# Four-round graph neural network over sorted edges, mean and max aggregation

A Trainium2 kernel in raw Bass, and a series of changes to it. Each change is traced through the code, then its result is given.

Four rounds each gather source rows from a DRAM table into an eight-slot ring, `rows`, by gpsimd's indirect DMAs, 391 groups of four columns per round. Tensor multiplies the rows by one-hot matrices that vector builds: rounds 0 and 1 sum segments directly, while rounds 2 and 3 first run a segmented maximum on vector. The windows are collected in `comp`, then a node phase of 14 chunks transposes them and spreads them to nodes with the one-hots in `spread_c`, which gpsimd and vector share. Scalar copies between PSUM and SBUF and applies activations, and sync moves tables, features and output. Named semaphores with counts per group, chunk and slot order all engines, since the one-hot buffers and the node-phase buffers share one arena and PSUM banks are reused.

## The inputs

The reference program's inputs, by name, type and shape:

~~~text
x: float32 [12500, 96]
src: int32 [200000]
dst: int32 [200000]
edge_attr_32: float32 [200000, 32]
L1_gnn_W1_msg: float32 [96, 96]
L1_gnn_W1_edge: float32 [32, 96]
L1_gnn_W1_root: float32 [96, 96]
L1_gnn_b1: float32 [96]
L1_gnn_W2_msg: float32 [96, 96]
L1_gnn_W2_edge: float32 [32, 96]
L1_gnn_W2_root: float32 [96, 96]
L1_gnn_b2: float32 [96]
~~~

## The kernel

This version passes the check below.

~~~python
from contextlib import ExitStack
import numpy as np
import concourse.bass as bass
from concourse import mybir
F32 = mybir.dt.float32
BF16 = mybir.dt.bfloat16
I32 = mybir.dt.int32
U32 = mybir.dt.uint32
ALU = mybir.AluOpType
ACT = mybir.ActivationFunctionType
AXIS = mybir.AxisListType
P = 128
N, D = 12500, 96
E, DE = 200000, 32
GRP = 4
GROUPS = -(-E // (P * GRP))
COLS = GROUPS * GRP
SLOTS = P * COLS
RING = 8
UNIT = 4
HOTS = 4
SCANS = 4
SWEEPS = -(-GROUPS // RING)
LAST = GROUPS - (SWEEPS - 1) * RING
W = GRP * P
TILES = -(-N // P)
LEFT = N - (TILES - 1) * P
CHUNK = 7
CHUNKS = TILES // CHUNK
NPAD = P * TILES
X = D + 2
WIDE = NPAD + P
BIG = float(np.finfo(np.float32).max)
EPS = 1e-5
SLOPE = 0.01
ROUNDS = 4
ARENA = 10112
BANK = 512
PREP_START = 3
PREP_ALL = 13
PREP_MAX = 17
assert CHUNK * CHUNKS == TILES and CHUNKS % 2 == 0 and RING == 2 * UNIT and UNIT < LAST < RING
assert 6 * COLS <= TILES * D and N < NPAD
def known(q):
    return isinstance(q, int)
def after(q, n):
    return q >= n if known(q) else True
def pipeline(engine, body, lag):
    first = 2 + lag + (2 + lag) % 2
    pairs = (CHUNKS - first - 1) // 2
    for k in range(first):
        body(k, k % 2)
    with engine.Fori(0, pairs) as i:
        for s in range(2):
            body(i * 2 + (first + s), s)
    for k in range(first + 2 * pairs, CHUNKS + lag):
        body(k, k % 2)
def has(k, lag):
    return 0 <= k - lag < CHUNKS if known(k) else True
def gnn(nc, x, srcs, cur, prev, nxt, cur_r, prev_r, eat, wm1, we1, wr1, b1, wm2, we2, wr2, b2, out):
    with ExitStack() as ctx:
        def sb(name, shape, dt=F32):
            return ctx.enter_context(nc.sbuf_tensor(name, shape, dt))
        def sem(name):
            return ctx.enter_context(nc.semaphore(name))
        def sems(name, of, slots=0):
            one = (lambda n: [sem(f"{n}_slot{s}") for s in range(slots)]) if slots else sem
            return {k: one(f"{name}_{k}") for k in of}
        flags = nc.dram_tensor("flags", (SLOTS,), F32).ap()
        tables = [nc.dram_tensor(f"table{r}", (NPAD, D), F32).ap() for r in range(ROUNDS)]
        comp = sb("comp", [X, WIDE])
        xs = sb("xs", [P, TILES * D])
        root = sb("root", [P, TILES * D])
        part = [root[:, k * COLS:(k + 1) * COLS] for k in range(6)]
        cur_i, prev_i, next_i = (part[k].bitcast(I32) for k in range(3))
        hi_i, relf = prev_i, part[1]
        node1, startf, endf = part[3:6]
        row_cur, row_prev, row_flag = part[0].bitcast(I32), part[1].bitcast(I32), part[2]
        src_sb = sb("src_sb", [P, COLS], U32)
        meta = sb("meta", [P, 3, COLS], BF16)
        start_b = sb("start_b", [P, COLS], BF16)
        base = sb("base", [1, COLS], I32)
        node_base = sb("node_base", [1, TILES], I32)
        base_f = sb("base_f", [1, TILES])
        counts = sb("counts", [1, TILES])
        rows = sb("rows", [P, RING, GRP, X])
        arena = sb("arena", [P, ARENA])
        def carve(at, shape, dt=F32, parts=P):
            n = int(np.prod(shape[1:]))
            w = n if dt == F32 else n // 2
            v = arena[0:parts, at:at + w]
            v = v if dt == F32 else v.bitcast(dt)
            names = "abcd"[:len(shape) - 1]
            if len(names) > 1:
                v = v.rearrange(f"p ({' '.join(names)}) -> p {' '.join(names)}",
                                **{c: m for c, m in zip(names, shape[1:])})
            return v, at + w
        hot, at = carve(0, [P, HOTS, GRP, P])
        tile_hot, at2 = carve(at, [P, HOTS, GRP, TILES], BF16)
        fe, at = carve(at, [P, 2, UNIT * W])
        run, at = carve(at, [D, SCANS, W], parts=D)
        runT, at = carve(at, [P, SCANS, GRP, D])
        assert max(at, at2) <= ARENA
        win_c, at = carve(0, [P, 2, CHUNK, X])
        spread_c, at = carve(at, [P, 2, CHUNK, P])
        hbuf, at = carve(at, [P, 2, CHUNK, D])
        nout, at = carve(at, [P, 2, CHUNK, D])
        hT, at = carve(at, [D + 1, 2, CHUNK * P], parts=D + 1)
        tmp, at = carve(at, [P, CHUNK, D])
        win_f, at = carve(at, [X, 2, CHUNK, P], parts=X)
        assert at <= ARENA
        scale = sb("scale", [P, TILES])
        rel_c = sb("rel_c", [P, 2, CHUNK])
        node_rel = sb("node_rel", [P, TILES])
        tile_at = sb("tile_at", [P, TILES])
        stats = sb("stats", [P, 2, CHUNK, 6])
        mv = sb("mv", [P, 2, CHUNK, 2])
        std = sb("std", [P, 2, CHUNK])
        rstd = sb("rstd", [P, 2, CHUNK])
        nbias = sb("nbias", [P, 2, CHUNK])
        eps = sb("eps", [P, 1])
        ident = sb("ident", [P, P])
        ident_b = sb("ident_b", [P, P], BF16)
        upto_b = sb("upto_b", [P, P], BF16)
        ones_b = sb("ones_b", [P, 1], BF16)
        iota_0 = sb("iota_0", [P, P])
        iota_1 = sb("iota_1", [P, P])
        iota_b = sb("iota_b", [P, P], BF16)
        wcat = sb("wcat", [D + 1, 2, 2 * D])
        we = sb("we", [P, 2, D])
        ps = ctx.enter_context(nc.psum_tensor("ps", [P, 8 * BANK], F32))
        WIN, ROWS, RUNT, COUNT = 0, 2 * BANK, 6 * BANK, 2 * BANK
        TRANS, PROD = 2 * BANK, 4 * BANK
        SPREAD = {0: (4 * BANK, 6 * BANK), 1: (0, 0), 2: (0, 0), 3: (4 * BANK, 6 * BANK)}
        LAG_SPREAD = {0: 1, 1: 0, 2: 0, 3: 1}
        LAG_PROD = {1: 2, 2: 2}
        LAGS = {0: 1, 1: 3, 2: 3, 3: 1}
        POOL_HOTS = {0: 2, 1: 7, 2: 5, 3: 4}
        rounds, sums, maxima, projected = range(ROUNDS), (0, 1), (2, 3), (1, 2)
        s_dst, s_next, s_src, s_w = sem("dst_in"), sem("next_dst_in"), sem("src_in"), sem("weights_in")
        s_row, flag_row, s_flags = sem("dst_rows_in"), sem("flag_row_steps"), sem("flags_stored")
        s_x = sems("x_in", range(CHUNKS // 2))
        const, xpad = sem("constants_made"), sem("x_padding_made")
        pool_go, dve_go = sem("pool_goes_on"), sem("dve_goes_on")
        prep, dveinit, cleared = sem("prep_steps"), sem("dve_init"), sem("comp_cleared")
        ranked = sem("ranks_in_psum")
        landed = {r: [sem(f"rows_landed_{r}_slot{k}") for k in range(RING)] for r in rounds}
        fe_in = sems("flags_and_edge_features_in", maxima, 2)
        ids_ready = sem("node_ids_in_rows")
        hot_ready, picked = sems("onehots_ready", rounds), sems("window_ready", rounds)
        folded = sems("window_in_comp", rounds)
        tile_ready, counted = sem("tile_onehots_ready"), sem("segments_counted")
        count_steps = sem("count_steps")
        rows_ps, scanned = sems("rows_in_psum", maxima), sems("scanned", maxima)
        runT_ps, runT_sb = sems("running_transposed", maxima), sems("running_in_sbuf", maxima)
        wins = sems("windows_copied", rounds)
        win_ps, win_sb = sems("windows_transposed", rounds), sems("windows_in_sbuf", rounds)
        spread_1h, spread_ps = sems("spread_onehots_of_pool", rounds), sems("nodes_in_psum", rounds)
        spread_1h_dve = sems("spread_onehots_of_dve", [r for r in rounds if POOL_HOTS[r] < CHUNK])
        rel_ready, stepA = sems("node_rel_ready", rounds), sems("node_steps", rounds)
        stats_done, aggr_done, std_done = (sems(n, (0, 1)) for n in ("stats_done", "aggr_done", "std_done"))
        rstd_done, nbias_done, normed = (sems(n, (0, 1)) for n in ("rstd_done", "nbias_done", "normed"))
        ht_ps, ht_sb = sems("transposed", projected), sems("transposes_copied", projected)
        prod, root_sb = sems("products_ready", projected), sems("root_ready", projected)
        out_sb = sems("table_rows_ready", projected)
        tstored = sems("table_stored", rounds, 2)
        out_stored = sem("output_stored")
        STEPS = {0: 4, 1: 2, 2: 2, 3: 3}
        READ = {0: 3, 1: 1, 2: 1, 3: 1}
        def table_view(t, q):
            return t[bass.ds(q * (CHUNK * P), CHUNK * P), :].rearrange("(t p) d -> p t d", p=P)
        def chunk(buffer, q):
            return buffer[:, bass.ds(q * (CHUNK * D), CHUNK * D)].rearrange("p (t d) -> p t d", t=CHUNK)
        def sweeps(engine, body):
            body(0, RING)
            with engine.Fori(1, SWEEPS - 1) as i:
                body(i, RING)
            body(SWEEPS - 1, LAST)
        def numbers(engine, ap):
            return nc.values_load_multi_w_load_instructions(
                ap, engines=[engine], min_val=0, max_val=NPAD,
                skip_runtime_bounds_check_because="ranks are below the count of nodes")[1]
        block = ctx.enter_context(nc.Block())
        @block.sync
        def _(sp):
            sp.wait_ge(xpad, 1)
            def load_x(g):
                t0, t1 = 2 * CHUNK * g, min(2 * CHUNK * (g + 1), TILES - 1)
                sp.dma_start(xs[:, t0 * D:t1 * D].rearrange("p (t d) -> p t d", d=D),
                             x[t0 * P:t1 * P, :].rearrange("(t p) d -> p t d", p=P)).then_inc(s_x[g], 16)
                if t1 == TILES - 1:
                    sp.dma_start(xs[0:LEFT, t1 * D:], x[t1 * P:N, :]).then_inc(s_x[g], 16)
            for g in range(3):
                load_x(g)
            for q in range(CHUNKS):
                sp.wait_ge(normed[0], q + 1)
                sp.dma_start(table_view(tables[0], q), hbuf[:, q % 2]).then_inc(tstored[0][q % 2], 16)
                if q % 2 == 0 and 3 + q // 2 < CHUNKS // 2:
                    load_x(3 + q // 2)
                elif q == 8:
                    sp.dma_start(src_sb[:, :], srcs.bitcast(U32)).then_inc(s_src, 16)
                elif q == 9:
                    sp.dma_start(cur_i, cur).then_inc(s_dst, 16)
                elif q == 10:
                    sp.dma_start(prev_i, prev).then_inc(s_dst, 16)
            sp.dma_start(next_i, nxt).then_inc(s_next, 16)
            def store_table(r):
                with sp.Fori(0, CHUNKS // 2) as i:
                    for s in range(2):
                        if r == 0:
                            sp.wait_ge(stepA[0], (i * 2 + s) * STEPS[0] + READ[0])
                        else:
                            sp.wait_ge(out_sb[r], i * 2 + (s + 1))
                        sp.dma_start(table_view(tables[r + 1], i * 2 + s), nout[:, s]).then_inc(tstored[r + 1][s], 16)
            def load_units(r):
                def unit(i, u, n):
                    if after(i, 1):
                        sp.wait_ge(scanned[r], i * RING + (u * UNIT - UNIT))
                    at = bass.ds(i * (RING * W) + u * UNIT * W, n * W)
                    sp.dma_start(fe[0:D, u, 0:n * W],
                                 flags[at].rearrange("(a n) -> a n", a=1).to_broadcast([D, n * W])).then_inc(fe_in[r][u], 16)
                    sp.dma_start(fe[D:P, u, 0:n * W], eat[:, at]).then_inc(fe_in[r][u], 16)
                for s in range(2):
                    sp.wait_ge(tstored[r][s], 16 * (CHUNKS // 2))
                sp.wait_ge(root_sb[r - 1], CHUNKS)
                for u in range(2):
                    unit(0, u, UNIT)
                with sp.Fori(1, SWEEPS - 1) as i:
                    for u in range(2):
                        unit(i, u, UNIT)
                unit(SWEEPS - 1, 0, UNIT)
                unit(SWEEPS - 1, 1, LAST - UNIT)
            store_table(0)
            sp.dma_start(row_cur, cur_r).then_inc(s_row, 16)
            sp.dma_start(row_prev, prev_r).then_inc(s_row, 16)
            sp.wait_ge(flag_row, 3)
            sp.dma_start(flags.rearrange("(p k) -> p k", p=P), row_flag).then_inc(s_flags, 16)
            store_table(1)
            sp.wait_ge(s_flags, 16)
            load_units(2)
            store_table(2)
            load_units(3)
            with sp.Fori(0, CHUNKS - 1) as q:
                sp.wait_ge(stepA[3], q * STEPS[3] + STEPS[3])
                sp.dma_start(table_view(out, q), chunk(xs, q)).then_inc(out_stored, 16)
            sp.wait_ge(stepA[3], CHUNKS * STEPS[3])
            t0 = TILES - CHUNK
            sp.dma_start(out[t0 * P:(TILES - 1) * P, :].rearrange("(t p) d -> p t d", p=P),
                         xs[:, t0 * D:(TILES - 1) * D].rearrange("p (t d) -> p t d", d=D)).then_inc(out_stored, 16)
            sp.dma_start(out[(TILES - 1) * P:N, :], xs[0:LEFT, (TILES - 1) * D:]).then_inc(out_stored, 16)
            sp.wait_ge(out_stored, 16 * (CHUNKS + 1))
        @block.gpsimd
        def _(pool):
            pool.memset(ident[:], 0.0).then_inc(const, 1)
            pool.memset(ident_b[:], 0.0).then_inc(const, 1)
            pool.memset(upto_b[:], 1.0).then_inc(const, 1)
            pool.memset(ones_b[:], 1.0).then_inc(const, 1)
            pool.wait_ge(const, 4)
            for eye in (ident, ident_b):
                pool.affine_select(out=eye[:], in_=eye[:], compare_op=ALU.not_equal, fill=1.0, base=0,
                                   pattern=[[-1, P]], channel_multiplier=1).then_inc(const, 1)
            pool.affine_select(out=upto_b[:], in_=upto_b[:], compare_op=ALU.is_ge, fill=0.0, base=0,
                               pattern=[[1, P]], channel_multiplier=-1).then_inc(const, 1)
            pool.wait_ge(const, 7)
            pool.affine_select(out=upto_b[:], in_=upto_b[:], compare_op=ALU.is_gt, fill=0.0, base=0,
                               pattern=[[0, P]], channel_multiplier=1).then_inc(const, 1)
            for to, w, step, first in ((iota_0, P, 1, 0), (iota_1, P, 1, 1), (iota_b, P, 1, 0), (tile_at, TILES, P, 0)):
                pool.iota(to[:], pattern=[[step, w]], base=first, channel_multiplier=0,
                          allow_small_or_imprecise_dtypes=True).then_inc(const, 1)
            pool.memset(comp[:], 0.0).then_inc(cleared, 1)
            pool.wait_ge(s_src, 16)
            for r in range(ROUNDS):
                for s in range(2):
                    pool.wait_ge(tstored[r][s], 16 * (CHUNKS // 2))
                used = picked[r] if r in sums else rows_ps[r]
                for g in range(GROUPS):
                    if g >= RING:
                        pool.wait_ge(used, g - RING + 1)
                    for j in range(GRP):
                        c = g * GRP + j
                        pool.indirect_dma_start(rows[:, g % RING, j, 0:D], None, tables[r][:, :],
                                                bass.IndirectOffsetOnAxis(src_sb[:, c:c + 1], 0)
                                                ).then_inc(landed[r][g % RING], 16)
                pool.wait_ge(folded[r], COLS)
                def spread(k, s):
                    if not has(k, 0):
                        return
                    pool.wait_ge(rel_ready[r], k + 1)
                    if after(k, 2):
                        pool.wait_ge(spread_ps[r], k - 1)
                    pool.sem_inc(pool_go, 1)
                    for j in range(POOL_HOTS[r]):
                        pool.tensor_scalar(spread_c[:, s, j, :], iota_1[:, :], rel_c[:, s, j:j + 1],
                                           None, ALU.is_equal).then_inc(spread_1h[r], 1)
                pipeline(pool, spread, 0)
        @block.scalar
        def _(act):
            act.wait_ge(dveinit, 1)
            for k, (wm, wr, b, wed) in enumerate(((wm1, wr1, b1, we1), (wm2, wr2, b2, we2))):
                act.dma_start(wcat[0:D, k, 0:D], wm).then_inc(s_w, 16)
                act.dma_start(wcat[0:D, k, D:2 * D], wr).then_inc(s_w, 16)
                act.dma_start(wcat[D:D + 1, k, D:2 * D], b.rearrange("(a d) -> a d", a=1)).then_inc(s_w, 16)
                act.dma_start(we[D:P, k, :], wed).then_inc(s_w, 16)
            def deviation(k, q, s):
                act.wait_ge(aggr_done[k], q * CHUNK + CHUNK)
                if after(q, 2):
                    act.wait_ge(rstd_done[k], q - 1)
                act.activation(std[:, s], mv[:, s, :, 1], ACT.Sqrt, bias=eps[:, 0:1]).then_inc(std_done[k], 1)
            def norm(k, q, s):
                act.wait_ge(nbias_done[k], q + 1)
                if after(q, 2):
                    if k == 0:
                        act.wait_ge(tstored[0][s], (q // 2) * 16)
                    else:
                        act.wait_ge(ht_ps[1], q - 1)
                for j in range(CHUNK):
                    m = act.activation(hbuf[:, s, j, :], xs[:, bass.ds(q * (CHUNK * D) + j * D, D)], ACT.Relu,
                                       bias=nbias[:, s, j:j + 1], scale=rstd[:, s, j:j + 1])
                m.then_inc(normed[k], 1)
            for q in range(CHUNKS + 1):
                if q < CHUNKS:
                    deviation(0, q, q % 2)
                if q:
                    norm(0, q - 1, (q - 1) % 2)
            for r in range(ROUNDS):
                def stage_ids(i, n):
                    for j in range(n):
                        g = i * RING + j
                        if after(i, 1):
                            act.wait_ge(picked[0], g - (RING - 1))
                        act.copy(rows[:, j, :, D + 1], node1[:, bass.ds(i * (RING * GRP) + j * GRP, GRP)]
                                 ).then_inc(ids_ready, 1)
                def copy_running(g, slot):
                    act.wait_ge(runT_ps[r], g + 1)
                    if after(g, SCANS):
                        act.wait_ge(picked[r], g - (SCANS - 1))
                    act.copy(runT[:, slot % SCANS].rearrange("p k d -> p (k d)"),
                             ps[:, RUNT + slot % 2 * BANK:RUNT + slot % 2 * BANK + GRP * D]).then_inc(runT_sb[r], 1)
                def windows(g, slot):
                    act.wait_ge(picked[r], g + 1)
                    for j, at in enumerate(numbers(act.engine, base[0:1, bass.ds(g * GRP, GRP)])):
                        if not (known(g) and g == 0 and j == 0):
                            act.wait_ge(folded[r], g * GRP + j)
                        act.copy(comp[0:D, bass.ds(at, P)], ps[0:D, WIN + slot % 2 * BANK + j * P:WIN + slot % 2 * BANK + (j + 1) * P]
                                 ).then_inc(folded[r], 1)
                def extract(i, n):
                    for j in range(n):
                        g = i * RING + j
                        if after(g, 1):
                            copy_running(g - 1, j - 1)
                        if after(g, 2):
                            windows(g - 2, j - 2)
                if r == 0:
                    act.wait_ge(prep, PREP_ALL)
                    sweeps(act, stage_ids)
                elif r in maxima:
                    sweeps(act, extract)
                    copy_running(GROUPS - 1, LAST - 1)
                    windows(GROUPS - 2, LAST - 2)
                    windows(GROUPS - 1, LAST - 1)
                act.wait_ge(folded[r], COLS)
                if r == 0:
                    act.wait_ge(count_steps, 4)
                def windows_of(k, s):
                    w = X if r == 0 else D
                    starts = numbers(act.engine, node_base[0:1, bass.ds(k * CHUNK, CHUNK)])
                    if after(k, 2):
                        act.wait_ge(win_ps[r], k - 1)
                    for j, at in enumerate(starts):
                        act.copy(win_f[0:w, s, j, :], comp[0:w, bass.ds(at, P)]).then_inc(wins[r], 1)
                def stage_rel(k, s):
                    if after(k, 2):
                        act.wait_ge(spread_1h[r], (k - 1) * POOL_HOTS[r])
                        if r in spread_1h_dve:
                            act.wait_ge(spread_1h_dve[r], (k - 1) * (CHUNK - POOL_HOTS[r]))
                    act.copy(rel_c[:, s], node_rel[:, bass.ds(k * CHUNK, CHUNK)]).then_inc(rel_ready[r], 1)
                def nodes(k, s):
                    if known(k) and k == 0:
                        if r:
                            stage_rel(0, 0)
                        windows_of(0, 0)
                    if has(k, 0):
                        act.wait_ge(win_ps[r], k + 1)
                        if after(k, 2):
                            act.wait_ge(spread_ps[r], k - 1)
                        w = X if r == 0 else D
                        act.copy(win_c[:, s, :, 0:w], ps[:, 0:CHUNK * P].rearrange("p (t c) -> p t c", c=P)[:, :, 0:w]
                                 ).then_inc(win_sb[r], 1)
                    if r in projected and has(k, LAG_PROD[r] + 1):
                        q, qs = k - LAG_PROD[r] - 1, (s + LAG_PROD[r] + 1) % 2
                        act.wait_ge(prod[r], q + 1)
                        if after(q, 2):
                            act.wait_ge(tstored[r + 1][qs], (q - qs) * 8)
                        pv = ps[:, PROD:PROD + CHUNK * 256].rearrange("p (t c) -> p t c", c=256)
                        act.copy(nout[:, qs], pv[:, :, 0:D]).then_inc(out_sb[r], 1)
                        rv = pv[:, :, D:2 * D]
                        if known(q) and q == CHUNKS - 1:
                            act.wait_ge(prod[r], CHUNKS + 1)
                            rv = ps[:, SPREAD[r][qs]:SPREAD[r][qs] + CHUNK * P].rearrange("p (t c) -> p t c", c=P)[:, :, 0:D]
                        act.copy(chunk(root, q), rv).then_inc(root_sb[r], 1)
                    if r == 1 and has(k, 1):
                        deviation(1, k - 1, 1 - s)
                    if not known(k) or k + 1 < CHUNKS:
                        if r:
                            stage_rel(k + 1, 1 - s)
                        windows_of(k + 1, 1 - s)
                    if r == 1 and has(k, 1):
                        norm(1, k - 1, 1 - s)
                pipeline(act, nodes, LAGS[r])
        @block.tensor
        def _(pe):
            pe.wait_ge(const, 12)
            pe.wait_ge(prep, PREP_START)
            for a in range(0, COLS, BANK):
                b = min(a + BANK, COLS)
                pe.matmul(ps[:, a:b], upto_b[:, :], start_b[:, a:b], start=True, stop=True)
            for a in range(0, COLS, BANK):
                b = min(a + BANK, COLS)
                m = pe.matmul(ps[0:1, 4 * BANK + a:4 * BANK + b], ones_b[:, :], start_b[:, a:b], start=True, stop=True)
            m.then_inc(ranked, 1)
            for r in range(ROUNDS):
                def sum_windows(i, n):
                    w = X if r == 0 else D
                    for j in range(n):
                        g = i * RING + j
                        pe.wait_ge(hot_ready[r], g + 1)
                        if r == 0:
                            pe.wait_ge(ids_ready, g + 1)
                        pe.wait_ge(landed[r][j], i * (16 * GRP) + 16 * GRP)
                        if after(g, 2):
                            pe.wait_ge(folded[r], g * GRP - GRP)
                        at = WIN + j % 2 * BANK
                        for k in range(GRP):
                            m = pe.matmul(ps[0:w, at + k * P:at + (k + 1) * P], rows[:, j, k, 0:w], hot[:, j % HOTS, k, :],
                                          start=True, stop=True)
                        m.then_inc(picked[r], 1)
                        if r == 0:
                            pe.wait_ge(tile_ready, g + 1)
                            last = known(g) and g == GROUPS - 1
                            pe.matmul(ps[0:1, COUNT:COUNT + GRP * TILES], ones_b[:, :],
                                      tile_hot[:, j % HOTS].rearrange("p k t -> p (k t)"),
                                      start=(known(g) and g == 0), stop=last, skip_group_check=True).then_inc(counted, 1)
                def rows_of(i, g, slot):
                    u, q = slot // UNIT, slot % UNIT
                    if q == 0:
                        pe.wait_ge(fe_in[r][u], i * 32 + 32)
                    pe.wait_ge(landed[r][slot], i * (16 * GRP) + 16 * GRP)
                    if after(g, 2):
                        pe.wait_ge(scanned[r], g - 1)
                    at = ROWS + slot % 2 * BANK
                    pe.matmul(ps[0:D, at:at + W], we[D:P, r - 2, :], fe[D:P, u, q * W:(q + 1) * W], start=True, stop=False)
                    for k in range(GRP):
                        m = pe.matmul(ps[0:D, at + k * P:at + (k + 1) * P], rows[:, slot, k, 0:D], ident[:, :],
                                      start=False, stop=(k == GRP - 1))
                    m.then_inc(rows_ps[r], 1)
                def back(g, slot):
                    pe.wait_ge(scanned[r], g + 1)
                    if after(g, 2):
                        pe.wait_ge(runT_sb[r], g - 1)
                    for k in range(GRP):
                        at = RUNT + slot % 2 * BANK + k * D
                        m = pe.transpose(ps[:, at:at + D], run[:, slot % SCANS, k * P:(k + 1) * P], ident[0:D, 0:D])
                    m.then_inc(runT_ps[r], 1)
                def pick(g, slot):
                    pe.wait_ge(runT_sb[r], g + 1)
                    pe.wait_ge(hot_ready[r], g + 1)
                    if after(g, 2):
                        pe.wait_ge(folded[r], g * GRP - GRP)
                    for k in range(GRP):
                        at = WIN + slot % 2 * BANK + k * P
                        m = pe.matmul(ps[0:D, at:at + P], runT[:, slot % SCANS, k, :], hot[:, slot % HOTS, k, :],
                                      start=True, stop=True)
                    m.then_inc(picked[r], 1)
                def max_windows(i, n):
                    for j in range(n):
                        g = i * RING + j
                        rows_of(i, g, j)
                        if after(g, 1):
                            back(g - 1, j - 1)
                        if after(g, 2):
                            pick(g - 2, j - 2)
                if r in sums:
                    pe.wait_ge(prep, PREP_ALL)
                    sweeps(pe, sum_windows)
                else:
                    if r == 2:
                        pe.wait_ge(s_w, 16 * 8)
                    sweeps(pe, max_windows)
                    back(GROUPS - 1, LAST - 1)
                    pick(GROUPS - 2, LAST - 2)
                    pick(GROUPS - 1, LAST - 1)
                pe.wait_ge(folded[r], COLS)
                w = X if r == 0 else D
                lag = LAG_SPREAD[r]
                def nodes(k, s):
                    if has(k, 0):
                        pe.wait_ge(wins[r], k * CHUNK + CHUNK)
                        if after(k, 1):
                            pe.wait_ge(win_sb[r], k)
                            if lag == 0:
                                pe.wait_ge(stepA[r], (k - 1) * STEPS[r] + READ[r])
                        for j in range(CHUNK):
                            m = pe.transpose(ps[:, j * P:j * P + w], win_f[0:w, s, j, :], ident[0:w, 0:w])
                        m.then_inc(win_ps[r], 1)
                    if r in projected and has(k, LAG_PROD[r]):
                        q, qs = k - LAG_PROD[r], (s + LAG_PROD[r]) % 2
                        if r == 1:
                            pe.wait_ge(normed[1], q + 1)
                        else:
                            pe.wait_ge(stepA[2], q * STEPS[2] + STEPS[2])
                        if after(q, 1):
                            pe.wait_ge(ht_sb[r], q)
                        for j in range(CHUNK):
                            m = pe.transpose(ps[0:D, TRANS + j * P:TRANS + (j + 1) * P], hbuf[:, qs, j, :], ident[:, :])
                        m.then_inc(ht_ps[r], 1)
                    if has(k, lag):
                        q, qs = k - lag, (s + lag) % 2
                        pe.wait_ge(win_sb[r], q + 1)
                        pe.wait_ge(spread_1h[r], q * POOL_HOTS[r] + POOL_HOTS[r])
                        if r in spread_1h_dve:
                            pe.wait_ge(spread_1h_dve[r], q * (CHUNK - POOL_HOTS[r]) + (CHUNK - POOL_HOTS[r]))
                        if lag and after(q, 2):
                            pe.wait_ge(stepA[r], (q - 2) * STEPS[r] + READ[r])
                        at_spread = SPREAD[r][qs]
                        for j in range(CHUNK):
                            m = pe.matmul(ps[:, at_spread + j * P:at_spread + j * P + w], spread_c[:, qs, j, :],
                                          win_c[:, qs, j, 0:w], start=True, stop=True)
                        m.then_inc(spread_ps[r], 1)
                    if r in projected and has(k, LAG_PROD[r]):
                        q, qs = k - LAG_PROD[r], (s + LAG_PROD[r]) % 2
                        pe.wait_ge(ht_sb[r], q + 1)
                        if after(q, 1):
                            pe.wait_ge(root_sb[r], q)
                        elif r == 1:
                            pe.wait_ge(s_w, 16 * 8)
                        last = known(q) and q == CHUNKS - 1
                        cols = D if last else 2 * D
                        for j in range(CHUNK):
                            m = pe.matmul(ps[:, PROD + 256 * j:PROD + 256 * j + cols], hT[:, qs, j * P:(j + 1) * P],
                                          wcat[:, r - 1, 0:cols], start=True, stop=True)
                        m.then_inc(prod[r], 1)
                        if last:
                            pe.wait_ge(stepA[r], q * STEPS[r] + READ[r])
                            at_spread = SPREAD[r][qs]
                            for j in range(CHUNK):
                                m = pe.matmul(ps[:, at_spread + j * P:at_spread + j * P + D], hT[:, qs, j * P:(j + 1) * P],
                                              wcat[:, r - 1, D:2 * D], start=True, stop=True)
                            m.then_inc(prod[r], 1)
                pipeline(pe, nodes, LAGS[r])
        @block.vector
        def _(dve):
            steps = [0]
            def step(ins):
                steps[0] += 1
                ins.then_inc(prep, 1)
                dve.wait_ge(prep, steps[0])
            dve.memset(wcat[:], 0.0).then_inc(dveinit, 1)
            dve.memset(xs[LEFT // 32 * 32:P, (TILES - 1) * D:], 0.0).then_inc(xpad, 1)
            step(dve.memset(eps[:], EPS))
            def stats_of(k, q, s):
                if after(q, 2):
                    dve.wait_ge(nbias_done[k], q - 1)
                    dve.wait_ge(std_done[k], q - 1)
                dve.sem_inc(dve_go, 1)
                for j in range(CHUNK):
                    dve.bn_stats(stats[:, s, j, :], xs[:, bass.ds(q * (CHUNK * D) + j * D, D)]
                                 ).then_inc(stats_done[k], 1)
                dve.wait_ge(stats_done[k], q * CHUNK + CHUNK)
                dve.sem_inc(dve_go, 1)
                for j in range(CHUNK):
                    dve.bn_aggr(mv[:, s, j, :], stats[:, s, j, :]).then_inc(aggr_done[k], 1)
            def invert(k, q, s):
                dve.wait_ge(std_done[k], q + 1)
                if after(q, 2):
                    dve.wait_ge(normed[k], q - 1)
                dve.reciprocal(rstd[:, s], std[:, s]).then_inc(rstd_done[k], 1)
                dve.wait_ge(rstd_done[k], q + 1)
                dve.scalar_tensor_tensor(nbias[:, s], mv[:, s, :, 0], -1.0, rstd[:, s], ALU.mult,
                                         ALU.mult).then_inc(nbias_done[k], 1)
            for q in range(CHUNKS + 1):
                if q < CHUNKS:
                    if q % 2 == 0:
                        dve.wait_ge(s_x[q // 2], 32 if q == CHUNKS - 2 else 16)
                    stats_of(0, q, q % 2)
                if q:
                    invert(0, q - 1, (q - 1) % 2)
            dve.wait_ge(s_dst, 32)
            step(dve.tensor_tensor(startf, cur_i, prev_i, ALU.not_equal))
            step(dve.tensor_copy(start_b[:], startf))
            assert steps[0] == PREP_START
            step(dve.tensor_scalar(hi_i, cur_i, 7, None, ALU.arith_shift_right))
            step(dve.scalar_tensor_tensor(node1, hi_i, 1.0, startf, ALU.add, ALU.mult))
            step(dve.tensor_scalar(meta[:, 1, :], node1, 1.0, None, ALU.subtract))
            dve.wait_ge(ranked, 1)
            step(dve.tensor_copy(relf, ps[:, 0:COLS]))
            step(dve.tensor_copy(meta[:, 0, :], relf))
            incl = part[3][0:1]
            tot = ps[0:1, 4 * BANK:4 * BANK + COLS]
            dve.wait_ge(const, 12)
            step(dve.tensor_tensor_scan(incl, iota_1[0:1, 0:1].to_broadcast([1, COLS]), tot, 0.0, ALU.mult, ALU.add))
            step(dve.tensor_tensor(incl, incl, tot, ALU.subtract))
            step(dve.scalar_tensor_tensor(base[:], incl, -1.0, startf[0:1], ALU.add, ALU.add))
            step(dve.scalar_tensor_tensor(node1, cur_i, 1.0, startf, ALU.add, ALU.mult))
            step(dve.memset(rows[:, :, :, D], 1.0))
            assert steps[0] == PREP_ALL
            for r in range(ROUNDS):
                def hots(g, slot):
                    if after(g, HOTS):
                        dve.wait_ge(picked[r], g - (HOTS - 1))
                    at = bass.ds(g * GRP, GRP)
                    rel = meta[:, 0 if r in sums else 2, at].unsqueeze(2).to_broadcast([P, GRP, P])
                    ids = iota_b[:, :].unsqueeze(1).to_broadcast([P, GRP, P])
                    dve.tensor_tensor(hot[:, slot % HOTS], ids, rel, ALU.is_equal).then_inc(hot_ready[r], 1)
                    if r == 0:
                        if after(g, HOTS):
                            dve.wait_ge(counted, g - (HOTS - 1))
                        tile = meta[:, 1, at].unsqueeze(2).to_broadcast([P, GRP, TILES])
                        ids = iota_b[:, 0:TILES].unsqueeze(1).to_broadcast([P, GRP, TILES])
                        dve.tensor_tensor(tile_hot[:, slot % HOTS], ids, tile, ALU.is_equal).then_inc(tile_ready, 1)
                def fold(g, slot):
                    w = X if r == 0 else D
                    dve.wait_ge(picked[r], g + 1)
                    for j, at in enumerate(numbers(dve.engine, base[0:1, bass.ds(g * GRP, GRP)])):
                        if not (known(g) and g * GRP + j == 0):
                            dve.wait_ge(folded[r], g * GRP + j)
                        win = comp[0:w, bass.ds(at, P)]
                        of = WIN + slot % 2 * BANK + j * P
                        dve.tensor_tensor(win, win, ps[0:w, of:of + P], ALU.add).then_inc(folded[r], 1)
                def scan(i, g, slot):
                    if slot % UNIT == 0:
                        dve.wait_ge(fe_in[r][slot // UNIT], i * 32 + 32)
                    dve.wait_ge(rows_ps[r], g + 1)
                    if after(g, SCANS):
                        dve.wait_ge(runT_ps[r], g - (SCANS - 1))
                    if known(g) and g == 0:
                        initial = 0.0
                    else:
                        dve.wait_ge(scanned[r], g)
                        initial = run[:, (slot - 1) % SCANS, W - 1:W]
                    q = slot % UNIT
                    dve.tensor_tensor_scan(run[:, slot % SCANS], fe[0:D, slot // UNIT, q * W:(q + 1) * W],
                                           ps[0:D, ROWS + slot % 2 * BANK:ROWS + slot % 2 * BANK + W], initial,
                                           ALU.min, ALU.max).then_inc(scanned[r], 1)
                def add_windows(i, n):
                    for j in range(n):
                        g = i * RING + j
                        if not (known(g) and g + 2 >= GROUPS):
                            hots(g + 2, j + 2)
                        fold(g, j)
                def run_maxima(i, n):
                    for j in range(n):
                        g = i * RING + j
                        scan(i, g, j)
                        hots(g, j)
                for s in range(2):
                    dve.wait_ge(tstored[r][s], 16 * (CHUNKS // 2))
                if r in sums:
                    hots(0, 0)
                    hots(1, 1)
                if r == 0:
                    dve.wait_ge(s_next, 16)
                    step(dve.tensor_tensor(endf, cur_i, next_i, ALU.not_equal))
                    step(dve.tensor_tensor(relf, relf, endf, ALU.mult))
                    step(dve.scalar_tensor_tensor(relf, endf, -1.0, relf, ALU.add, ALU.add))
                    step(dve.tensor_copy(meta[:, 2, :], relf))
                    assert steps[0] == PREP_MAX
                    dve.wait_ge(cleared, 1)
                if r == 1:
                    dve.wait_ge(wins[0], TILES)
                    dve.memset(comp[0:D, :], 0.0).then_inc(cleared, 1)
                    dve.wait_ge(cleared, 2)
                    dve.wait_ge(s_row, 32)
                    dve.tensor_tensor(row_flag, row_cur, row_prev, ALU.not_equal).then_inc(flag_row, 1)
                    dve.wait_ge(flag_row, 1)
                    dve.tensor_scalar(row_flag, row_flag, -2.0, 1.0, ALU.mult, ALU.add).then_inc(flag_row, 1)
                    dve.wait_ge(flag_row, 2)
                    dve.tensor_scalar(row_flag, row_flag, BIG, None, ALU.mult).then_inc(flag_row, 1)
                sweeps(dve, add_windows if r in sums else run_maxima)
                if r == 0:
                    dve.wait_ge(counted, GROUPS)
                    count = ps[0:1, COUNT:COUNT + GRP * TILES].rearrange("p (k t) -> p t k", k=GRP)
                    dve.tensor_reduce(counts[:], count, AXIS.X, ALU.add).then_inc(count_steps, 1)
                    dve.wait_ge(count_steps, 1)
                    dve.tensor_tensor_scan(base_f[:], iota_1[0:1, 0:1].to_broadcast([1, TILES]), counts[:], 0.0,
                                           ALU.mult, ALU.add).then_inc(count_steps, 1)
                    dve.wait_ge(count_steps, 2)
                    dve.tensor_tensor(base_f[:], base_f[:], counts[:], ALU.subtract).then_inc(count_steps, 1)
                    dve.wait_ge(count_steps, 3)
                    dve.tensor_copy(node_base[:], base_f[:]).then_inc(count_steps, 1)
                dve.wait_ge(folded[r], COLS)
                lag = LAG_SPREAD[r]
                if r in projected:
                    dve.memset(hT[D:D + 1], 1.0).then_inc(dve_go, 1)
                def spread_of(k, s):
                    dve.wait_ge(rel_ready[r], k + 1)
                    if after(k, 2):
                        dve.wait_ge(spread_ps[r], k - 1)
                    for j in range(POOL_HOTS[r], CHUNK):
                        dve.tensor_scalar(spread_c[:, s, j, :], iota_1[:, :], rel_c[:, s, j:j + 1],
                                          None, ALU.is_equal).then_inc(spread_1h_dve[r], 1)
                def nodes(k, s):
                    if r == 0 and has(k, 0):
                        dve.wait_ge(win_sb[0], k + 1)
                        if after(k, 2):
                            dve.wait_ge(spread_1h[0], (k - 1) * POOL_HOTS[0])
                            dve.wait_ge(spread_1h_dve[0], (k - 1) * (CHUNK - POOL_HOTS[0]))
                        at = bass.ds(k * CHUNK, CHUNK)
                        dve.tensor_tensor(rel_c[:, s], win_c[:, s, :, D + 1], tile_at[:, at],
                                          ALU.subtract).then_inc(rel_ready[0], 1)
                        dve.tensor_tensor(node_rel[:, at], win_c[:, s, :, D + 1], tile_at[:, at],
                                          ALU.subtract).then_inc(dve_go, 1)
                    if r in projected and has(k, LAG_PROD[r]):
                        q, qs = k - LAG_PROD[r], (s + LAG_PROD[r]) % 2
                        dve.wait_ge(ht_ps[r], q + 1)
                        if after(q, 2):
                            dve.wait_ge(prod[r], q - 1)
                        dve.tensor_copy(hT[0:D, qs, :], ps[0:D, TRANS:TRANS + CHUNK * P]).then_inc(ht_sb[r], 1)
                    if r == 1 and has(k, 1):
                        invert(1, k - 1, 1 - s)
                    if r in spread_1h_dve:
                        if lag == 0:
                            if known(k) and k == 0:
                                spread_of(0, 0)
                            if not known(k) or k + 1 < CHUNKS:
                                spread_of(k + 1, 1 - s)
                        elif has(k, 0):
                            spread_of(k, s)
                    if not has(k, lag):
                        return
                    q, qs = k - lag, (s + lag) % 2
                    n = STEPS[r]
                    def a(ins, done):
                        ins.then_inc(stepA[r], 1)
                        if done < n:
                            dve.wait_ge(stepA[r], q * n + done)
                    dve.wait_ge(spread_ps[r], q + 1)
                    sv = ps[:, SPREAD[r][qs]:SPREAD[r][qs] + CHUNK * P].rearrange("p (t c) -> p t c", c=P)
                    agg, here = sv[:, :, 0:D], chunk(xs, q)
                    at = bass.ds(q * CHUNK, CHUNK)
                    by = scale[:, at].unsqueeze(2).to_broadcast([P, CHUNK, D])
                    if after(q, 1):
                        dve.wait_ge(stepA[r], q * n)
                    if r == 0:
                        a(dve.tensor_scalar(scale[:, at], sv[:, :, D], 1.0, None, ALU.max), 1)
                        dve.sem_inc(dve_go, 1)
                        a(dve.reciprocal(scale[:, at], scale[:, at]), 2)
                        if after(q, 2):
                            dve.wait_ge(tstored[1][qs], (q - qs) * 8)
                        a(dve.tensor_tensor(nout[:, qs], agg, by, ALU.mult), 3)
                        a(dve.scalar_tensor_tensor(here, nout[:, qs], 0.5, here, ALU.mult, ALU.add), 4)
                    elif r == 1:
                        a(dve.tensor_tensor(tmp[:], agg, by, ALU.mult), 1)
                        a(dve.scalar_tensor_tensor(here, tmp[:], 0.5, here, ALU.mult, ALU.add), 2)
                        dve.wait_ge(stepA[1], q * n + n)
                        stats_of(1, q, qs)
                    else:
                        if not after(q, 1):
                            dve.wait_ge(root_sb[r - 1], CHUNKS)
                        a(dve.tensor_tensor(tmp[:], agg, chunk(root, q), ALU.add), 1)
                        if r == 2 and after(q, 2):
                            dve.wait_ge(ht_ps[2], q - 1)
                        a(dve.scalar_tensor_tensor(hbuf[:, qs], tmp[:], SLOPE, tmp[:], ALU.mult, ALU.max), 2)
                        if r == 3:
                            a(dve.tensor_tensor(here, here, hbuf[:, qs], ALU.add), 3)
                pipeline(dve, nodes, LAGS[r])
_INS = ["x", "srcs", "cur", "prev", "nxt", "cur_r", "prev_r", "eat", "W1_msg", "W1_edge", "W1_root", "b1",
        "W2_msg", "W2_edge", "W2_root", "b2"]
def kernel(x, src, dst, edge_attr_32, L1_gnn_W1_msg, L1_gnn_W1_edge, L1_gnn_W1_root, L1_gnn_b1,
           L1_gnn_W2_msg, L1_gnn_W2_edge, L1_gnn_W2_root, L1_gnn_b2):
    import concourse.bacc as bacc
    from concourse.bass_utils import run_bass_kernel_spmd as run
    def by_batch(v):
        return np.ascontiguousarray(v.reshape(COLS, P).T)
    fill = SLOTS - E
    srcs = by_batch(np.pad(np.asarray(src), (0, fill)))
    dsts = np.pad(np.pad(np.asarray(dst), (1, 0), constant_values=-1), (0, fill + 1), constant_values=-2)
    prev, cur, nxt = (by_batch(dsts[k:k + SLOTS]) for k in range(3))
    prev_r, cur_r = (dsts[k:k + SLOTS].reshape(P, COLS) for k in range(2))
    eat = np.pad(np.asarray(edge_attr_32).T, ((0, 0), (0, fill)))
    values = [x, srcs, cur, prev, nxt, cur_r, prev_r, eat, L1_gnn_W1_msg, L1_gnn_W1_edge, L1_gnn_W1_root, L1_gnn_b1,
              L1_gnn_W2_msg, L1_gnn_W2_edge, L1_gnn_W2_root, L1_gnn_b2]
    nc = bacc.Bacc("TRN2", target_bir_lowering=False, num_devices=1)
    arrays, args = {}, []
    for name, value in zip(_INS, values):
        a = np.ascontiguousarray(value)
        arrays[f"in_{name}"] = a
        args.append(nc.dram_tensor(f"in_{name}", a.shape, mybir.dt.from_np(a.dtype), kind="ExternalInput").ap())
    args.append(nc.dram_tensor("out_0", (N, D), F32, kind="ExternalOutput").ap())
    gnn(nc, *args)
    r = run(nc, [arrays], core_ids=[0])
    return r.results[0]["out_0"]
~~~

## The check

Each version is built for the chip and then run in the instruction-level simulator with its race detector on. The run must end, and the outputs must be finite and agree with the reference within bounds. A version can fail by a data race (a PSUM bank conflict among them), a semaphore race, a deadlock, NaN or inf, wrong values, a read of memory that it has not written, or a refusal by the build. The simulator fills memory that was never written with NaN and refuses most reads of bytes that still belong to an earlier tile.

## Change 1, to the kernel above

~~~diff
--- before.py
+++ after.py
@@ -135,7 +135,7 @@
         LAG_SPREAD = {0: 1, 1: 0, 2: 0, 3: 1}
         LAG_PROD = {1: 2, 2: 2}
         LAGS = {0: 1, 1: 3, 2: 3, 3: 1}
-        POOL_HOTS = {0: 2, 1: 7, 2: 5, 3: 4}
+        POOL_HOTS = {0: 3, 1: 7, 2: 5, 3: 4}
         rounds, sums, maxima, projected = range(ROUNDS), (0, 1), (2, 3), (1, 2)
         s_dst, s_next, s_src, s_w = sem("dst_in"), sem("next_dst_in"), sem("src_in"), sem("weights_in")
         s_row, flag_row, s_flags = sem("dst_rows_in"), sem("flag_row_steps"), sem("flags_stored")
@@ -146,7 +146,7 @@
         ranked = sem("ranks_in_psum")
         landed = {r: [sem(f"rows_landed_{r}_slot{k}") for k in range(RING)] for r in rounds}
         fe_in = sems("flags_and_edge_features_in", maxima, 2)
-        ids_ready = sem("node_ids_in_rows")
+        ids_ready, ids_placed = sem("node_ids_in_rows"), sem("column_numbers_in_psum")
         hot_ready, picked = sems("onehots_ready", rounds), sems("window_ready", rounds)
         folded = sems("window_in_comp", rounds)
         tile_ready, counted = sem("tile_onehots_ready"), sem("segments_counted")
~~~

The change raises `POOL_HOTS[0]` from 2 to 3, so in round 0 gpsimd builds three of each chunk's seven `spread_c` one-hots and vector four, and it declares a semaphore `ids_placed`. Two things are to be checked: whether the waits on `spread_1h[0]` and `spread_1h_dve[0]` still cover every reader of `rel_c[:, s]` before its rewrite, and whether nothing depends on a count of `ids_placed`.

In round 0 vector writes `rel_c[:, s]` for chunk k. Its readers are gpsimd's `for j in range(POOL_HOTS[r])`, now j = 0 to 2, and vector's `for j in range(POOL_HOTS[r], CHUNK)`, j = 3 to 6. Each one-hot adds 1, so chunks 0 to k - 2 add 3(k - 1) to `spread_1h[0]` and 4(k - 1) to `spread_1h_dve[0]`. Before rewriting the slot vector waits for `(k - 1) * POOL_HOTS[0]` and `(k - 1) * (CHUNK - POOL_HOTS[0])`, which are these two sums; at k = 2 they are 3 and 4. Both queues are strict FIFO, so chunk k - 1 cannot supply the counts early. Both readers of chunk k - 2 have therefore finished. Tensor waits for 3q + 3 and 4q + 4, all seven one-hots of chunk q.

`ids_placed` stands on its declaration line only: no `then_inc` adds to it and no `wait_ge` names it. Its value stays 0 and no engine is held by it. It brings the declared semaphores to 145, inside the 256 of a NeuronCore.

Verdict: it passes the check.

Result: the version passed the check.

## Change 2, to the kernel above

~~~diff
--- before.py
+++ after.py
@@ -130,6 +130,8 @@
         we = sb("we", [P, 2, D])
         ps = ctx.enter_context(nc.psum_tensor("ps", [P, 8 * BANK], F32))
         WIN, ROWS, RUNT, COUNT = 0, 2 * BANK, 6 * BANK, 2 * BANK
+        IDS = 4 * BANK
+        ids = ps[:, IDS:IDS + P]
         TRANS, PROD = 2 * BANK, 4 * BANK
         SPREAD = {0: (4 * BANK, 6 * BANK), 1: (0, 0), 2: (0, 0), 3: (4 * BANK, 6 * BANK)}
         LAG_SPREAD = {0: 1, 1: 0, 2: 0, 3: 1}
@@ -146,7 +148,7 @@
         ranked = sem("ranks_in_psum")
         landed = {r: [sem(f"rows_landed_{r}_slot{k}") for k in range(RING)] for r in rounds}
         fe_in = sems("flags_and_edge_features_in", maxima, 2)
-        ids_ready = sem("node_ids_in_rows")
+        ids_ready, ids_placed = sem("node_ids_in_rows"), sem("column_numbers_in_psum")
         hot_ready, picked = sems("onehots_ready", rounds), sems("window_ready", rounds)
         folded = sems("window_in_comp", rounds)
         tile_ready, counted = sem("tile_onehots_ready"), sem("segments_counted")
@@ -350,20 +352,29 @@
                             copy_running(g - 1, j - 1)
                         if after(g, 2):
                             windows(g - 2, j - 2)
+                if r:
+                    act.wait_ge(win_sb[r - 1], CHUNKS)
+                    act.wait_ge(stepA[r - 1], CHUNKS * STEPS[r - 1])
+                    if r - 1 in projected:
+                        act.wait_ge(root_sb[r - 1], CHUNKS)
+                else:
+                    act.wait_ge(const, 12)
+                    act.wait_ge(prep, PREP_ALL)
+                act.copy(ids, iota_b[:, :]).then_inc(ids_placed, 1)
                 if r == 0:
-                    act.wait_ge(prep, PREP_ALL)
                     sweeps(act, stage_ids)
                 elif r in maxima:
                     sweeps(act, extract)
                     copy_running(GROUPS - 1, LAST - 1)
                     windows(GROUPS - 2, LAST - 2)
                     windows(GROUPS - 1, LAST - 1)
-                act.wait_ge(folded[r], COLS)
                 if r == 0:
                     act.wait_ge(count_steps, 4)
-                def windows_of(k, s):
+                ahead = 1 if r == 1 else 2
+                def starts_of(k):
+                    return numbers(act.engine, node_base[0:1, bass.ds(k * CHUNK, CHUNK)])
+                def windows_of(k, s, starts):
                     w = X if r == 0 else D
-                    starts = numbers(act.engine, node_base[0:1, bass.ds(k * CHUNK, CHUNK)])
                     if after(k, 2):
                         act.wait_ge(win_ps[r], k - 1)
                     for j, at in enumerate(starts):
@@ -378,7 +389,11 @@
                     if known(k) and k == 0:
                         if r:
                             stage_rel(0, 0)
-                        windows_of(0, 0)
+                        first = starts_of(0)
+                        act.wait_ge(folded[r], COLS)
+                        windows_of(0, 0, first)
+                        if ahead == 2:
+                            windows_of(1, 1, starts_of(1))
                     if has(k, 0):
                         act.wait_ge(win_ps[r], k + 1)
                         if after(k, 2):
@@ -403,7 +418,8 @@
                     if not known(k) or k + 1 < CHUNKS:
                         if r:
                             stage_rel(k + 1, 1 - s)
-                        windows_of(k + 1, 1 - s)
+                    if not known(k) or k + ahead < CHUNKS:
+                        windows_of(k + ahead, (s + ahead) % 2, starts_of(k + ahead))
                     if r == 1 and has(k, 1):
                         norm(1, k - 1, 1 - s)
                 pipeline(act, nodes, LAGS[r])
@@ -609,14 +625,13 @@
                         dve.wait_ge(picked[r], g - (HOTS - 1))
                     at = bass.ds(g * GRP, GRP)
                     rel = meta[:, 0 if r in sums else 2, at].unsqueeze(2).to_broadcast([P, GRP, P])
-                    ids = iota_b[:, :].unsqueeze(1).to_broadcast([P, GRP, P])
-                    dve.tensor_tensor(hot[:, slot % HOTS], ids, rel, ALU.is_equal).then_inc(hot_ready[r], 1)
+                    dve.tensor_tensor(hot[:, slot % HOTS], ids.unsqueeze(1).to_broadcast([P, GRP, P]), rel, ALU.is_equal).then_inc(hot_ready[r], 1)
                     if r == 0:
                         if after(g, HOTS):
                             dve.wait_ge(counted, g - (HOTS - 1))
                         tile = meta[:, 1, at].unsqueeze(2).to_broadcast([P, GRP, TILES])
-                        ids = iota_b[:, 0:TILES].unsqueeze(1).to_broadcast([P, GRP, TILES])
-                        dve.tensor_tensor(tile_hot[:, slot % HOTS], ids, tile, ALU.is_equal).then_inc(tile_ready, 1)
+                        dve.tensor_tensor(tile_hot[:, slot % HOTS], ids[:, 0:TILES].unsqueeze(1).to_broadcast([P, GRP, TILES]),
+                                          tile, ALU.is_equal).then_inc(tile_ready, 1)
                 def fold(g, slot):
                     w = X if r == 0 else D
                     dve.wait_ge(picked[r], g + 1)
@@ -654,6 +669,7 @@
                         hots(g, j)
                 for s in range(2):
                     dve.wait_ge(tstored[r][s], 16 * (CHUNKS // 2))
+                dve.wait_ge(ids_placed, r + 1)
                 if r in sums:
                     hots(0, 0)
                     hots(1, 1)
~~~

The change reads the one-hot comparison's column numbers from PSUM, where scalar copies `iota_b` each round, and moves scalar's window copies earlier outside round 1. Two things are to be checked: whether bank 4 holds `ids` untouched from the copy to the last `hots` of each round, and whether `win_f`, `rel_c` and `comp` are free and final when `windows_of` and `stage_rel` reach them.

`ids` is the first 128 columns of bank 4. During the sweeps tensor writes banks 0 and 1, bank 2 in round 0, and 2, 3, 6 and 7 in rounds 2 and 3. Bank 4's other users are the rank totals, read before `prep` reaches 13, and the node phases. Scalar copies after `PREP_ALL` or after `stepA[r - 1]` is complete, with `root_sb[r - 1]` at 14 following projected rounds. Vector waits for `ids_placed` at r + 1, and tensor enters its node phase past `hot_ready[r]` 391 and, in round 0, `tile_ready` 391. Every comparison thus finds intact columns, with one PSUM input, the limit that the Trainium skill (PSUM — Partial Sum Buffer) gives.

`windows_of(0, 0, first)` follows `folded[r]` at 1564, so `comp` is final and `runT`, which shares arena columns with `win_f`, has been read. `windows_of(k + 2)` reuses slot s after `win_ps[r]` reaches k + 1, chunk k's transposes. The loop's last k is 11, giving chunk 13. `stage_rel(0, 0)` follows `stepA[r - 1]`, whose last step needed `spread_ps[r - 1]` 14 and so every earlier read of `rel_c`.

Verdict: it passes the check.

Result: the version passed the check.

## Change 3, on top of change 2

~~~diff
--- before.py
+++ after.py
@@ -20,6 +20,7 @@
 UNIT = 4
 HOTS = 4
 SCANS = 4
+FLIGHT = 2
 SWEEPS = -(-GROUPS // RING)
 LAST = GROUPS - (SWEEPS - 1) * RING
 W = GRP * P
@@ -137,7 +138,7 @@
         LAG_SPREAD = {0: 1, 1: 0, 2: 0, 3: 1}
         LAG_PROD = {1: 2, 2: 2}
         LAGS = {0: 1, 1: 3, 2: 3, 3: 1}
-        POOL_HOTS = {0: 2, 1: 7, 2: 5, 3: 4}
+        POOL_HOTS = {0: 3, 1: 7, 2: 5, 3: 4}
         rounds, sums, maxima, projected = range(ROUNDS), (0, 1), (2, 3), (1, 2)
         s_dst, s_next, s_src, s_w = sem("dst_in"), sem("next_dst_in"), sem("src_in"), sem("weights_in")
         s_row, flag_row, s_flags = sem("dst_rows_in"), sem("flag_row_steps"), sem("flags_stored")
@@ -278,6 +279,9 @@
                 for g in range(GROUPS):
                     if g >= RING:
                         pool.wait_ge(used, g - RING + 1)
+                    if g >= FLIGHT:
+                        h = g - FLIGHT
+                        pool.wait_ge(landed[r][h % RING], (h // RING + 1) * (16 * GRP))
                     for j in range(GRP):
                         c = g * GRP + j
                         pool.indirect_dma_start(rows[:, g % RING, j, 0:D], None, tables[r][:, :],
~~~

The change makes gpsimd wait, before gathering group `g`, until group `g - FLIGHT` has landed, and moves one round 0 one-hot per chunk from vector to gpsimd. Two things are to be checked: whether each awaited count of `landed[r][h % RING]` is exactly the one reached by gathers already issued, and whether the waits on `spread_1h[0]` and `spread_1h_dve[0]` match the new split of `spread_c`.

When gpsimd reaches group g it has issued groups 0 to g - 1, and h is g - 2. The groups issued on slot `h % RING` are h, h - 8 and so on, `h // RING + 1` of them, each with four gathers of 16. Their sum is `(h // RING + 1) * (16 * GRP)`, exactly the awaited count: 64 at g = 2, and 128 at g = 10 for groups 0 and 8 of slot 0. The slot's next group, h + 8 = g + 6, is not issued yet. The wait thus passes only when all those gathers have landed, and it has one meaning. These gathers were issued after the table was stored and need nothing further from another engine, so the wait ends.

In round 0 gpsimd now builds j = 0 to 2 of `spread_c` and vector j = 3 to 6. Tensor waits for 3q + 3 on `spread_1h[0]` and 4q + 4 on `spread_1h_dve[0]`, covering all seven. Vector rewrites `rel_c[:, s]` past 3(k - 1) and 4(k - 1), the sums over chunks 0 to k - 2.

Verdict: it passes the check.

Result: the version passed the check.

## Change 4, on top of change 3

~~~diff
--- before.py
+++ after.py
@@ -279,9 +279,6 @@
                 for g in range(GROUPS):
                     if g >= RING:
                         pool.wait_ge(used, g - RING + 1)
-                    if g >= FLIGHT:
-                        h = g - FLIGHT
-                        pool.wait_ge(landed[r][h % RING], (h // RING + 1) * (16 * GRP))
                     for j in range(GRP):
                         c = g * GRP + j
                         pool.indirect_dma_start(rows[:, g % RING, j, 0:D], None, tables[r][:, :],
~~~

The change removes gpsimd's wait on `landed` for group `g - FLIGHT`, leaving the wait on `used` as the only pacing of the gathers within a round. Two things are to be checked: whether `used` alone keeps a gather from overwriting a slot of `rows` that tensor still reads, and whether tensor's waits on `landed[r][j]` name counts that only fully landed groups can reach.

Group g writes columns `0:D` of slot `g % RING`, last read by tensor for group g - 8. From g = 8 gpsimd waits for `used` at `g - RING + 1`, which is g - 7. In rounds 0 and 1 that is `picked[r]`, added by the last of group g - 8's four window matmuls; in rounds 2 and 3 it is `rows_ps[r]`, added by the last identity matmul on the slot. Matmuls complete in program order, so all four reads are over. The first eight groups of a later round follow gpsimd's own wait for `folded[r]` at 1564 in the preceding round, past all its reads.

For group g = 8i + j tensor waits for `landed[r][j]` at `i * (16 * GRP) + 16 * GRP`, 64(i + 1). Groups j, j + 8, up to g add 64 each. Group g + 8 cannot be issued before `used` reaches g + 1, after tensor has passed this wait. The Trainium skill (DMA: Bandwidth & Descriptors) has all 16 engines post an increment per software-generated DMA, so the full sum requires every gather on the slot to have landed.

Verdict: it passes the check.

Result: the version passed the check.

## Change 5, on top of change 2

~~~diff
--- before.py
+++ after.py
@@ -20,6 +20,7 @@
 UNIT = 4
 HOTS = 4
 SCANS = 4
+DEEP = 4
 SWEEPS = -(-GROUPS // RING)
 LAST = GROUPS - (SWEEPS - 1) * RING
 W = GRP * P
@@ -137,7 +138,7 @@
         LAG_SPREAD = {0: 1, 1: 0, 2: 0, 3: 1}
         LAG_PROD = {1: 2, 2: 2}
         LAGS = {0: 1, 1: 3, 2: 3, 3: 1}
-        POOL_HOTS = {0: 2, 1: 7, 2: 5, 3: 4}
+        POOL_HOTS = {0: 3, 1: 7, 2: 5, 3: 4}
         rounds, sums, maxima, projected = range(ROUNDS), (0, 1), (2, 3), (1, 2)
         s_dst, s_next, s_src, s_w = sem("dst_in"), sem("next_dst_in"), sem("src_in"), sem("weights_in")
         s_row, flag_row, s_flags = sem("dst_rows_in"), sem("flag_row_steps"), sem("flags_stored")
@@ -280,6 +281,9 @@
                         pool.wait_ge(used, g - RING + 1)
                     for j in range(GRP):
                         c = g * GRP + j
+                        if c >= DEEP:
+                            h, k = (c - DEEP) // GRP, (c - DEEP) % GRP
+                            pool.wait_ge(landed[r][h % RING], h // RING * (16 * GRP) + 16 * (k + 1))
                         pool.indirect_dma_start(rows[:, g % RING, j, 0:D], None, tables[r][:, :],
                                                 bass.IndirectOffsetOnAxis(src_sb[:, c:c + 1], 0)
                                                 ).then_inc(landed[r][g % RING], 16)
~~~

The change makes gpsimd wait on `landed` for the gather `DEEP` columns earlier before issuing each gather, and gives gpsimd three round 0 one-hots per chunk. Two things are to be checked: whether each count `h // RING * (16 * GRP) + 16 * (k + 1)` identifies one definite set of finished gathers, and whether `rel_c` and `spread_c` stay guarded under the new `POOL_HOTS[0]`.

With `DEEP` at 4, h is g - 1 and k equals j. At c = 4 in round 0 gpsimd has issued group 0's four gathers with no wait between them, all incrementing `landed[0][0]`. It then waits on that semaphore for 0 + 16·1 = 16. The Trainium skill (DMA: Bandwidth & Descriptors) says that nothing orders DMAs across the 16 engines, and that one DMA's increments can fill the count meant for another in flight. The value 16 can come from column 0, from column 3 or from parts of several. It identifies no definite gather. At k = 1 and 2 the counts 32 and 48 are equally open; only 64 at k = 3 is the slot's whole sum. On a chip this wait merely paces issue: column 4 goes to slot 1 of `rows`, and tensor reads slot 0 past 64.

`rel_c` is rewritten past 3(k - 1) and 4(k - 1), and tensor awaits 3q + 3 and 4q + 4, so both buffers are guarded. Those lines belong to the node phase; the ambiguous wait at c = 4 is met first, a semaphore race.

Verdict: it fails with a semaphore race.

Result: the version failed with a semaphore race.

~~~text
SemaphoreRace: Pool (I-334) waits for semaphore $122 rows_landed_0_slot0 >= 16, which can be met by Pool (I-322) (incremented it to 16) and also by Pool (I-331) (incremented it to 64): on hardware the wait may pass after either.
~~~
